# A change to a kernel

A Trainium2 kernel in Tile. Each change is traced through the code before it is run; then its result is given, and at the end why.

## The inputs

From the reference program:

~~~python
kernel_name = 'mk_recurrent_d1_jaxref_r4_bd9711'
_drawn_inputs = setup_inputs
def setup_inputs(seed: int=0):
    np.random.seed(seed)
    _w = jnp.asarray
    def _L0_attn_setup():
        import jax, jax.numpy as jnp
        import numpy as np
        BH = 32
        BW = 32
        key = jax.random.key(seed)
        k1, k2, k3, k4 = jax.random.split(key, 4)
        B, S, K, N = (2, 512, 1024, 1024)
        data = jax.random.normal(k1, (B, S, K), dtype=jnp.float32)
        weight = jax.random.normal(k2, (N, K), dtype=jnp.float32) * 0.02
        bias = jax.random.normal(k3, (N,), dtype=jnp.float32) * 0.02
        Nb, Kb = (N // BH, K // BW)
        block_on = jax.random.uniform(k4, (Nb, Kb)) < 0.3
        mask = jnp.repeat(jnp.repeat(block_on, BH, axis=0), BW, axis=1).astype(jnp.int32)
        return {'data': data, 'mask': mask, 'weight': weight, 'bias': bias}
    _L0_attn_in = _L0_attn_setup()
    def _L0_ffn_setup():
        import jax, jax.numpy as jnp
        import numpy as np
        import math
        B, S, IN, OUT = (4, 512, 1024, 1024)
        E, R, K = (8, 64, 128)
        SCALE = 64.0 / 64.0
        MULTIPLIER = 1.0
        key = jax.random.key(seed)
        ks = jax.random.split(key, 6)
        return {'x': jax.random.normal(ks[0], (B, S, IN), jnp.float32), 'W_org': jax.random.normal(ks[1], (OUT, IN), jnp.float32) * 0.02, 'lora_down': jax.random.normal(ks[2], (E, IN, R), jnp.float32) * 0.02, 'lora_up': jax.random.normal(ks[3], (E, R, OUT), jnp.float32) * 0.02, 'lora_keys': jax.random.normal(ks[4], (E, K), jnp.float32), 'Wq': jax.random.normal(ks[5], (K, IN), jnp.float32) * 0.02}
    _L0_ffn_in = _L0_ffn_setup()
    _d = {'L0_attn_data': _L0_attn_in['data'], 'L0_attn_mask': _L0_attn_in['mask'], 'L0_attn_weight': _L0_attn_in['weight'], 'L0_attn_bias': _L0_attn_in['bias'], 'L0_ffn_W_org': _L0_ffn_in['W_org'], 'L0_ffn_lora_down': _L0_ffn_in['lora_down'], 'L0_ffn_lora_up': _L0_ffn_in['lora_up'], 'L0_ffn_lora_keys': _L0_ffn_in['lora_keys'], 'L0_ffn_Wq': _L0_ffn_in['Wq']}
    _x0 = _d['L0_attn_data']
    _d['L0_attn_data'] = jax.random.normal(jax.random.fold_in(jax.random.key(seed), 1), (2, 1024, 1024), dtype=_x0.dtype)
    del _x0
    return _d
def setup_inputs(seed=0):
    import zlib
    import numpy as np
    out = dict(_drawn_inputs(seed))
    spreads = {}
    factors = {'L0_attn_bias': 8.0,
     'L0_ffn_lora_down': 8.0,
     'L0_ffn_lora_up': 8.0,
     'L0_ffn_lora_keys': 8.0,
     'L0_ffn_Wq': 8.0}
    for name, (base, spread) in spreads.items():
        noise = np.random.default_rng([zlib.crc32(name.encode()), seed]).standard_normal(out[name].shape)
        drawn = base * np.exp(spread * noise) if base else spread * noise
        out[name] = jnp.asarray(drawn.astype(out[name].dtype))
    for name, factor in factors.items():
        out[name] = (out[name] * factor).astype(out[name].dtype)
    return out
~~~

## The kernel

This version passes the check below.

~~~python
import math
from contextlib import ExitStack
import concourse.bass as bass
import concourse.tile as tile
from concourse import mybir
from concourse._compat import with_exitstack
from concourse.masks import make_identity
F32 = mybir.dt.float32
F32R = mybir.dt.float32r
BF16 = mybir.dt.bfloat16
I32 = mybir.dt.int32
AF = mybir.ActivationFunctionType
ALU = mybir.AluOpType
AX = mybir.AxisListType
P = 128
B = 2
S = 1024
D = 1024
NKT = D // P
NH = 512
NQ = 256
TPB = S // P
E_, R_, KQ = 8, 64, 128
EPS = 1e-5
@with_exitstack
def kernel_body(
    ctx: ExitStack,
    tc: tile.TileContext,
    x: bass.AP,
    xT: bass.AP,
    maskT: bass.AP,
    wT: bass.AP,
    bias: bass.AP,
    worgT: bass.AP,
    down: bass.AP,
    up: bass.AP,
    keysT: bass.AP,
    wqT: bass.AP,
    out: bass.AP,
):
    nc = tc.nc
    cpool = ctx.enter_context(tc.tile_pool(name="const", bufs=1))
    wpool = ctx.enter_context(tc.tile_pool(name="wslot", bufs=2))
    xpool = ctx.enter_context(tc.tile_pool(name="xg", bufs=2))
    cupool = ctx.enter_context(tc.tile_pool(name="cu", bufs=1))
    stash_p = ctx.enter_context(tc.tile_pool(name="stash", bufs=8))
    nat = ctx.enter_context(tc.tile_pool(name="nat", bufs=3))
    stage = ctx.enter_context(tc.tile_pool(name="stage", bufs=2))
    small = ctx.enter_context(tc.tile_pool(name="small", bufs=2))
    ps_acc = ctx.enter_context(tc.tile_pool(name="ps_acc", bufs=4, space=bass.MemoryType.PSUM))
    ps_w = ctx.enter_context(tc.tile_pool(name="ps_w", bufs=2, space=bass.MemoryType.PSUM))
    ps_s = ctx.enter_context(tc.tile_pool(name="ps_s", bufs=2, space=bass.MemoryType.PSUM))
    ident = cpool.tile([P, P], F32, name="ident")
    make_identity(nc, ident)
    ones_r = cpool.tile([P, P], F32R, name="ones_r")
    nc.vector.memset(ones_r.bitcast(F32), 1.0)
    inv_s = cpool.tile([P, 1], F32, name="inv_s")
    nc.vector.memset(inv_s, 1.0 / S)
    mhalf = cpool.tile([P, 1], F32, name="mhalf")
    nc.vector.memset(mhalf, -0.5)
    ebase = cpool.tile([P, E_], F32, name="ebase")
    nc.vector.memset(ebase, math.e)
    blockones = cpool.tile([P, P], F32, name="blockones")
    nc.vector.memset(blockones, 0.0)
    for k in range(4):
        nc.vector.memset(blockones[32 * k : 32 * (k + 1), 32 * k : 32 * (k + 1)], 1.0)
    keys_sb = cpool.tile([P, E_], F32, name="keys_sb")
    bias_bc = cpool.tile([P, D], F32, name="bias_bc")
    wq_sb = cpool.tile([P, NKT, P], F32, name="wq_sb")
    m_sb = cpool.tile([P, NKT, 32], F32, name="m_sb")
    rstd = cpool.tile([P, B * TPB], F32, name="rstd")
    acc = [cpool.tile([P, D], F32, name=f"acc{b}", tag="acc") for b in range(B)]
    xg = {}
    negm = {}
    def stats(t, xn):
        st = small.tile([P, 2, 6], F32, name="st", bufs=3)
        for h in range(2):
            nc.vector.bn_stats(st[:, h, :], xn[:, h * NH : (h + 1) * NH])
        mv = small.tile([P, 2], F32, name="mv", bufs=10)
        nc.vector.bn_aggr(mv, st)
        ve = small.tile([P, 1], F32, name="ve", bufs=3)
        nc.gpsimd.tensor_scalar(ve, mv[:, 1:2], EPS, None, ALU.add)
        r = rstd[:, t : t + 1]
        nc.gpsimd.tensor_tensor(r, ve, mhalf, ALU.pow)
        mr = small.tile([P, 1], F32, name="mr", bufs=3)
        nc.gpsimd.tensor_scalar(mr, mv[:, 0:1], r, -1.0, ALU.mult, ALU.mult)
        return mv[:, 0:1], mr
    def normed(b, i, src, dst):
        t = b * TPB + i
        mean, mr = stats(t, src)
        negm[t] = mean
        nc.scalar.activation(dst, src, AF.Identity, bias=mr, scale=rstd[:, t : t + 1])
    def nat_tile(b, i):
        t = b * TPB + i
        xn = nat.tile([P, D], F32, name="xnat", tag="nat")
        nc.sync.dma_start(xn, x[t * P : (t + 1) * P, :])
        if i == 0:
            normed(b, i, xn, acc[b])
        else:
            normed(b, i, xn, xn)
            nc.vector.tensor_tensor(acc[b], acc[b], xn, ALU.add)
    def group(b, g):
        if (b, g) not in xg:
            xg[(b, g)] = xpool.tile([P, NKT, 2, NH], F32R, name="xgrp", tag="xg")
        return xg[(b, g)]
    def tok_direct(b, i, xn):
        t = b * TPB + i
        nc.sync.dma_start(xn, x[t * P : (t + 1) * P, :])
        normed(b, i, xn, xn)
        g, j = divmod(i, 4)
        dst = group(b, g)
        cols = slice(j * P, (j + 1) * P)
        for h in range(2):
            pool, tag = ((ps_s, "ps_s"), (ps_w, "psw"))[h]
            pt = pool.tile([P, 4, P], F32, name="pt", tag=tag)
            for k in range(4):
                kt = 4 * h + k
                nc.tensor.transpose(pt[:, k, :], xn[:, kt * P : (kt + 1) * P], ident)
            hi = dst[:, 4 * h : 4 * h + 4, 0, cols]
            nc.scalar.copy(hi, pt)
            nc.vector.tensor_tensor(dst[:, 4 * h : 4 * h + 4, 1, cols], pt, hi.bitcast(F32), ALU.subtract)
    def turn_group(b, g, xs, sums):
        dst = group(b, g)
        for kt in range(NKT):
            pool, tag = ((ps_s, "ps_s"), (ps_w, "psw"))[kt % 2]
            pt = pool.tile([P, NH], F32, name="pt", tag=tag)
            for j in range(4):
                nc.tensor.transpose(pt[:, j * P : (j + 1) * P], xs[:, j, kt * P : (kt + 1) * P], ident)
            hi = dst[:, kt, 0, :]
            nc.scalar.activation(hi, pt, AF.Copy, accum_out=sums[:, kt : kt + 1])
            nc.vector.tensor_tensor(dst[:, kt, 1, :], pt, hi.bitcast(F32), ALU.subtract)
    mean_ps = {}
    def mean_row(b, g):
        mean_ps[(b, g)] = ps_s.tile([P, NH], F32, name="mean_ps", tag="ps_s")
    def mean_tile(b, i):
        t = b * TPB + i
        g, j = divmod(i, 4)
        dh = small.tile([P, P], F32R, name="dh")
        dl = small.tile([P, P], F32R, name="dl")
        nc.vector.tensor_scalar(dh, ident, negm[t], None, ALU.mult)
        nc.vector.scalar_tensor_tensor(
            dl, ident, negm[t], dh.bitcast(F32), ALU.mult, ALU.subtract
        )
        o = mean_ps[(b, g)][:, j * P : (j + 1) * P]
        nc.tensor.matmul(o, lhsT=ones_r, rhs=dh, start=True, stop=False)
        nc.tensor.matmul(o, lhsT=ones_r, rhs=dl, start=False, stop=True)
    def xprep(b, g, off, ntok):
        dst = group(b, g)
        nk = NH // ntok
        t0 = b * S + g * NH + off
        for k0 in range(0, NKT, nk):
            st = stage.tile([P, nk, ntok], F32, name="xt", tag="st", bufs=6)
            nc.sync.dma_start(
                st,
                xT[k0 * P : (k0 + nk) * P, t0 : t0 + ntok].rearrange(
                    "(k p) t -> p k t", p=P
                ),
            )
            mb = mean_ps[(b, g)][:, off : off + ntok].unsqueeze(1).to_broadcast([P, nk, ntok])
            nc.vector.tensor_tensor(st, st, mb, ALU.subtract)
            hi = dst[:, k0 : k0 + nk, 0, off : off + ntok]
            nc.scalar.copy(hi, st)
            nc.vector.tensor_tensor(
                dst[:, k0 : k0 + nk, 1, off : off + ntok], st, hi.bitcast(F32), ALU.subtract
            )
    def mask_quarter(qr, hold=None):
        s8 = small.tile([P, NKT, 8], F32, name="s8")
        for c in range(2):
            if hold is not None:
                mt = hold[:, 4 * c : 4 * c + 4, :]
            else:
                mt = nat.tile([P, 4, NQ], I32, name="mt", tag="nat")
            nc.sync.dma_start(
                mt,
                maskT[4 * c * P : 4 * (c + 1) * P, qr * NQ : (qr + 1) * NQ].rearrange("(k p) n -> p k n", p=P),
            )
            nc.vector.tensor_reduce(
                s8[:, 4 * c : 4 * c + 4, :], mt.rearrange("p k (b i) -> p k b i", i=32), AX.X, ALU.add
            )
        mp = ps_s.tile([P, NKT * 8], F32, name="mp", tag="ps_s")
        nc.tensor.matmul(mp, lhsT=blockones, rhs=s8.rearrange("p k b -> p (k b)"), start=True, stop=True)
        nc.vector.tensor_scalar(
            m_sb[:, :, 8 * qr : 8 * (qr + 1)], mp.rearrange("p (k b) -> p k b", b=8), 0.0, None, ALU.is_gt
        )
    def new_slot():
        return wpool.tile([P, NKT, 2, NH], F32R, name="slot", tag="w")
    def s_chunk(dst, h, kt):
        st = stage.tile([P, NH], F32, name="ws", tag="st", bufs=6)
        nc.sync.dma_start(st, wT[kt * P : (kt + 1) * P, h * NH : (h + 1) * NH])
        nc.vector.tensor_tensor(
            st.rearrange("p (b i) -> p b i", i=32),
            st.rearrange("p (b i) -> p b i", i=32),
            m_sb[:, kt, 16 * h : 16 * (h + 1)].unsqueeze(2).to_broadcast([P, 16, 32]),
            ALU.mult,
        )
        hi = dst[:, kt, 0, :]
        nc.scalar.copy(hi, st)
        nc.vector.tensor_tensor(dst[:, kt, 1, :], st, hi.bitcast(F32), ALU.subtract)
    def s_quarter(dst, qr, hold):
        c0 = qr * NQ
        cols = slice(c0 % NH, c0 % NH + NQ)
        for k0 in range(0, NKT, 4):
            nc.sync.dma_start(
                hold[:, k0 : k0 + 4, :],
                wT[k0 * P : (k0 + 4) * P, c0 : c0 + NQ].rearrange("(k p) n -> p k n", p=P),
            )
        for k0 in range(0, NKT, 2):
            st = hold[:, k0 : k0 + 2, :]
            for kt in range(k0, k0 + 2):
                v = hold[:, kt, :].rearrange("p (b i) -> p b i", i=32)
                nc.vector.tensor_tensor(
                    v, v, m_sb[:, kt, 8 * qr : 8 * (qr + 1)].unsqueeze(2).to_broadcast([P, 8, 32]), ALU.mult
                )
            hi = dst[:, k0 : k0 + 2, 0, cols]
            nc.scalar.copy(hi, st)
            nc.vector.tensor_tensor(dst[:, k0 : k0 + 2, 1, cols], st, hi.bitcast(F32), ALU.subtract)
    csel = {}
    def coeffs(b, sums=None):
        mp = ps_s.tile([P, NKT], F32, name="mxp", tag="ps_s")
        for kt in range(NKT):
            nc.tensor.matmul(
                mp[:, kt : kt + 1], lhsT=acc[b][:, kt * P : (kt + 1) * P], rhs=inv_s, start=True, stop=True
            )
        ms = small.tile([P, NKT], F32, name="ms")
        if sums is None:
            nc.vector.tensor_copy(ms, mp)
        else:
            nc.vector.scalar_tensor_tensor(ms, sums, 1.0 / S, mp, ALU.mult, ALU.add)
        qp = ps_s.tile([P, 1], F32, name="qp", tag="ps_s")
        for kt in range(NKT):
            nc.tensor.matmul(
                qp, lhsT=wq_sb[:, kt, :], rhs=ms[:, kt : kt + 1], start=kt == 0, stop=kt == NKT - 1
            )
        qb = small.tile([P, P], F32, name="qb", bufs=1)
        nc.vector.tensor_copy(qb, qp.to_broadcast([P, P]))
        sp = ps_s.tile([P, E_], F32, name="sp", tag="ps_s")
        nc.tensor.matmul(sp, lhsT=qb, rhs=keys_sb, start=True, stop=True)
        sc = small.tile([P, E_], F32, name="sc")
        nc.vector.tensor_scalar(sc, sp, 1.0 / math.sqrt(KQ), None, ALU.mult)
        mx = small.tile([P, 1], F32, name="mx")
        nc.vector.tensor_reduce(mx, sc, AX.X, ALU.max)
        nc.vector.tensor_scalar(sc, sc, mx, None, ALU.subtract)
        ex = small.tile([P, E_], F32, name="ex")
        nc.gpsimd.tensor_tensor(ex, ebase, sc, ALU.pow)
        sm = small.tile([P, 1], F32, name="sm")
        nc.vector.tensor_reduce(sm, ex, AX.X, ALU.add)
        rs = small.tile([P, 1], F32, name="rs")
        nc.vector.reciprocal(rs, sm)
        nc.vector.tensor_scalar(ex, ex, rs, None, ALU.mult)
        c = small.tile([P, 4], F32, name="c")
        e2 = ex.rearrange("p (j two) -> p two j", two=2)
        nc.vector.tensor_copy(c[0:64, :], e2[0:64, 0, :])
        nc.vector.tensor_copy(c[64:128, :], e2[64:128, 1, :])
        csel[b] = c
    cu = {}
    def scale_up(b, h):
        t = cupool.tile([P, 4, 2, NH], F32R, name="cut", tag="cu")
        for c in range(4):
            st = stage.tile([P, NH], F32, name="us", tag="st", bufs=6)
            nc.sync.dma_start(st, up[c * P : (c + 1) * P, h * NH : (h + 1) * NH])
            s = csel[b][:, c : c + 1]
            hi = t[:, c, 0, :]
            nc.scalar.activation(hi, st, AF.Copy, scale=s)
            nc.vector.scalar_tensor_tensor(
                t[:, c, 1, :], st, s, hi.bitcast(F32), ALU.mult, ALU.subtract
            )
        cu[(b, h)] = t
    def y_chunk(dst, b, h, kt):
        ds = stage.tile([P, 4, P], F32, name="ds", tag="st", bufs=6)
        nc.sync.dma_start(ds, down[kt])
        dhi = stage.tile([P, 4, P], F32R, name="dhi", bufs=2)
        dlo = stage.tile([P, 4, P], F32R, name="dlo", bufs=2)
        nc.scalar.copy(dhi, ds)
        nc.vector.tensor_tensor(dlo, ds, dhi.bitcast(F32), ALU.subtract)
        ws = stage.tile([P, NH], F32, name="wo", tag="st", bufs=6)
        nc.sync.dma_start(ws, worgT[kt * P : (kt + 1) * P, h * NH : (h + 1) * NH])
        u = cu[(b, h)]
        ps = ps_w.tile([P, NH], F32, name="psw", tag="psw")
        for c in range(4):
            nc.tensor.matmul(ps, lhsT=dhi[:, c, :], rhs=u[:, c, 0, :], start=c == 0, stop=False)
            nc.tensor.matmul(ps, lhsT=dhi[:, c, :], rhs=u[:, c, 1, :], start=False, stop=False)
            nc.tensor.matmul(ps, lhsT=dlo[:, c, :], rhs=u[:, c, 0, :], start=False, stop=c == 3)
        nc.vector.tensor_tensor(ws, ws, ps, ALU.add)
        hi = dst[:, kt, 0, :]
        nc.scalar.copy(hi, ws)
        nc.vector.tensor_tensor(dst[:, kt, 1, :], ws, hi.bitcast(F32), ALU.subtract)
    stash = {}
    def gemm(b, i, w, c0=0, n=NH):
        ps = ps_acc.tile([P, NH], F32, name="acc_ps", tag="acc_ps")[:, :n]
        g, j = divmod(i, 4)
        xs = xg[(b, g)]
        cols = slice(j * P, (j + 1) * P)
        wc = slice(c0, c0 + n)
        for kt in range(NKT):
            nc.tensor.matmul(ps, lhsT=xs[:, kt, 0, cols], rhs=w[:, kt, 0, wc], start=kt == 0, stop=False)
            nc.tensor.matmul(ps, lhsT=xs[:, kt, 0, cols], rhs=w[:, kt, 1, wc], start=False, stop=False)
            nc.tensor.matmul(ps, lhsT=xs[:, kt, 1, cols], rhs=w[:, kt, 0, wc], start=False, stop=kt == NKT - 1)
        return ps
    def s_evac(o, ps, b, i, c0, n):
        if b == 0:
            nc.vector.tensor_tensor(o, ps, bias_bc[:, c0 : c0 + n], ALU.add)
        else:
            t = b * TPB + i
            nc.vector.scalar_tensor_tensor(
                o, ps, rstd[:, t : t + 1], bias_bc[:, c0 : c0 + n], ALU.mult, ALU.add
            )
    def y_evac(o, ps, b, i):
        t = b * TPB + i
        nc.scalar.activation(o, ps, AF.Silu, scale=1.0 if b == 0 else rstd[:, t : t + 1])
    def quarter_tile(b, h, i, w, qr):
        if qr == 0:
            stash[(b, h, i)] = stash_p.tile([P, NH], F32, name="stash", tag="stash")
        c0 = qr * NQ
        s_evac(stash[(b, h, i)][:, c0 : c0 + NQ], gemm(b, i, w, c0, NQ), b, i, h * NH + c0, NQ)
    def phase_tile(kind, b, h, i, w, final):
        t = b * TPB + i
        if final:
            res = stage.tile([P, NH], F32, name="res", tag="res", bufs=2)
            nc.sync.dma_start(res, x[t * P : (t + 1) * P, h * NH : (h + 1) * NH])
        ps = gemm(b, i, w)
        if final:
            mine = stage.tile([P, NH], F32, name="mine", tag="g", bufs=2)
        else:
            mine = stash_p.tile([P, NH], F32, name="stash", tag="stash")
        if kind == "s":
            s_evac(mine, ps, b, i, h * NH, NH)
        else:
            y_evac(mine, ps, b, i)
        if not final:
            stash[(b, h, i)] = mine
            return
        nc.vector.tensor_tensor(mine, mine, stash[(b, h, i)], ALU.mult)
        nc.vector.tensor_tensor(res, res, mine, ALU.add)
        nc.sync.dma_start(out[t * P : (t + 1) * P, h * NH : (h + 1) * NH], res)
    def phase(kind, b, h, w, final, before):
        for i in range(TPB):
            for job in before.get(i, []):
                job()
            phase_tile(kind, b, h, i, w, final)
    J = lambda f, *a: (lambda: f(*a))
    s0 = new_slot()
    ramp = wpool.tile([P, 4, 2, D], F32, name="ramp", tag="w")
    mh = [ramp[:, q, :, :].rearrange("p a (k n) -> p (a k) n", n=NQ).bitcast(I32) for q in range(2)]
    wh = [ramp[:, 2 + q, :, :].rearrange("p a (k n) -> p (a k) n", n=NQ) for q in range(2)]
    xlate = cupool.tile([P, 4, D], F32, name="xlate", tag="cu")
    xearly = [acc[0]] + [None] * 3
    sums = small.tile([P, NKT], F32, name="sums", bufs=1)
    def early(i):
        if i > 0:
            xearly[i] = nat.tile([P, D], F32, name="xnat", tag="nat")
        tok_direct(0, i, xearly[i])
    early(0)
    mask_quarter(0, mh[0])
    s_quarter(s0, 0, wh[0])
    early(1)
    nc.sync.dma_start(bias_bc, bias.partition_broadcast(P))
    quarter_tile(0, 0, 0, s0, 0)
    early(2)
    early(3)
    quarter_tile(0, 0, 1, s0, 0)
    mask_quarter(1, mh[1])
    s_quarter(s0, 1, wh[1])
    quarter_tile(0, 0, 2, s0, 0)
    quarter_tile(0, 0, 3, s0, 0)
    for j in range(4):
        nc.sync.dma_start(xlate[:, j, :], x[(4 + j) * P : (5 + j) * P, :])
        normed(0, 4 + j, xlate[:, j, :], xlate[:, j, :])
        quarter_tile(0, 0, j, s0, 1)
    nc.sync.dma_start(wq_sb, wqT.rearrange("(k p) q -> p k q", p=P))
    nc.sync.dma_start(keys_sb, keysT)
    turn_group(0, 1, xlate, sums)
    for i in range(1, 4):
        nc.vector.tensor_tensor(acc[0], acc[0], xearly[i], ALU.add)
    y00 = new_slot()
    coeffs(0, sums)
    scale_up(0, 0)
    for i in range(4, TPB):
        phase_tile("s", 0, 0, i, s0, False)
        y_chunk(y00, 0, 0, 2 * i - 8)
        y_chunk(y00, 0, 0, 2 * i - 7)
    y01 = new_slot()
    jobs = {i: [J(y_chunk, y01, 0, 1, i)] for i in range(TPB)}
    jobs[0].insert(0, J(scale_up, 0, 1))
    jobs[1].append(J(mask_quarter, 2))
    jobs[3].append(J(mask_quarter, 3))
    phase("y", 0, 0, y00, True, jobs)
    s1 = new_slot()
    jobs = {i: [J(s_chunk, s1, 1, i), J(nat_tile, 1, i)] for i in range(TPB)}
    phase("y", 0, 1, y01, False, jobs)
    y11 = new_slot()
    jobs = {i: [J(y_chunk, y11, 1, 1, i)] for i in range(TPB)}
    jobs[0] = [J(coeffs, 1), J(scale_up, 1, 1)] + jobs[0]
    def means(b, g):
        mean_row(b, g)
        for j in range(4):
            mean_tile(b, 4 * g + j)
    jobs[4] += [J(means, 1, 0), J(xprep, 1, 0, 0, NH)]
    phase("s", 0, 1, s1, True, jobs)
    jobs = {0: [J(means, 1, 1), J(xprep, 1, 1, 0, NH)]}
    phase("s", 1, 1, s1, False, jobs)
    y10 = new_slot()
    jobs = {i: [J(y_chunk, y10, 1, 0, i)] for i in range(TPB)}
    jobs[0].insert(0, J(scale_up, 1, 0))
    phase("y", 1, 1, y11, True, jobs)
    s0 = new_slot()
    jobs = {i: [J(s_chunk, s0, 0, i)] for i in range(TPB)}
    phase("y", 1, 0, y10, False, jobs)
    phase("s", 1, 0, s0, True, {})
_ORDER = ["x", "xT", "maskT", "wT", "bias", "worgT", "down", "up", "keysT", "wqT"]
def _layout(inputs):
    import numpy as np
    a = {k: np.asarray(v) for k, v in inputs.items()}
    x = a["L0_attn_data"].reshape(B * S, D)
    down = (
        a["L0_ffn_lora_down"].transpose(0, 2, 1).reshape(4, P, NKT, P).transpose(2, 1, 0, 3)
    )
    return {
        "x": x,
        "xT": x.T,
        "maskT": a["L0_attn_mask"].T,
        "wT": a["L0_attn_weight"].T,
        "bias": a["L0_attn_bias"],
        "worgT": a["L0_ffn_W_org"].T,
        "down": down,
        "up": a["L0_ffn_lora_up"].reshape(E_ * R_, D),
        "keysT": a["L0_ffn_lora_keys"].T,
        "wqT": a["L0_ffn_Wq"].T,
    }
def kernel(**inputs):
    import numpy as np
    import concourse.bacc as bacc
    from concourse.bass_utils import run_bass_kernel_spmd
    nc = bacc.Bacc("TRN2", target_bir_lowering=False, num_devices=1, dynamic_dma_scratch_size=SCRATCH)
    arrays, args = {}, []
    laid = _layout(inputs)
    for name in _ORDER:
        v = np.ascontiguousarray(laid[name])
        arrays[f"in_{name}_dram"] = v
        args.append(
            nc.dram_tensor(f"in_{name}_dram", v.shape, mybir.dt.from_np(v.dtype), kind="ExternalInput").ap()
        )
    args.append(nc.dram_tensor("out_0_dram", (B * S, D), F32, kind="ExternalOutput").ap())
    with tile.TileContext(nc, schedule_with_timeline_sim=True) as tc:
        kernel_body(tc, *args)
    r = run_bass_kernel_spmd(nc, [arrays], core_ids=[0])
    return r.results[0]["out_0_dram"].reshape(B, S, D)
SCRATCH = 1024
~~~

## The check

Each version is built for the chip and then run in the instruction-level simulator with its race detector on. The run must end, and the outputs must be finite and agree with the reference within bounds. A version can fail by a data race, a semaphore race, a deadlock, NaN or inf, wrong values, a read of memory that it has not written, or a refusal by the build. The simulator fills memory that was never written with NaN and refuses most reads of bytes that still belong to an earlier tile. Tile gives a tile its slot at its first write; tiles of one tag take their slots in the order in which the code first writes them, while other ready work may be reordered; a deadlock over slots is found when the kernel is built.

## Change 1, to the kernel above

~~~diff
--- before.py
+++ after.py
@@ -28,7 +28,7 @@
     tc: tile.TileContext,
     x: bass.AP,
     xT: bass.AP,
-    maskT: bass.AP,
+    mask: bass.AP,
     wT: bass.AP,
     bias: bass.AP,
     worgT: bass.AP,
@@ -60,10 +60,19 @@
     nc.vector.memset(mhalf, -0.5)
     ebase = cpool.tile([P, E_], F32, name="ebase")
     nc.vector.memset(ebase, math.e)
-    blockones = cpool.tile([P, P], F32, name="blockones")
-    nc.vector.memset(blockones, 0.0)
-    for k in range(4):
-        nc.vector.memset(blockones[32 * k : 32 * (k + 1), 32 * k : 32 * (k + 1)], 1.0)
+    expand = cpool.tile([P, NKT * P], BF16, name="expand")
+    nc.vector.memset(expand, 1.0)
+    ex4 = expand.rearrange("p (kb i) -> p kb i", i=32)
+    nc.gpsimd.affine_select(
+        out=ex4, in_=ex4, compare_op=ALU.is_ge, fill=0.0, base=0,
+        pattern=[[-4, 32], [0, 32]], channel_multiplier=1,
+    )
+    nc.gpsimd.affine_select(
+        out=ex4, in_=ex4, compare_op=ALU.is_ge, fill=0.0, base=3,
+        pattern=[[4, 32], [0, 32]], channel_multiplier=-1,
+    )
+    pick4 = cpool.tile([P, 4], F32, name="pick4")
+    nc.vector.tensor_reduce(pick4, ident.rearrange("p (a j) -> p j a", j=4), AX.X, ALU.add)
     keys_sb = cpool.tile([P, E_], F32, name="keys_sb")
     bias_bc = cpool.tile([P, D], F32, name="bias_bc")
     wq_sb = cpool.tile([P, NKT, P], F32, name="wq_sb")
@@ -105,7 +114,8 @@
         return xg[(b, g)]
     def tok_direct(b, i, xn):
         t = b * TPB + i
-        nc.sync.dma_start(xn, x[t * P : (t + 1) * P, :])
+        for h in range(2):
+            nc.sync.dma_start(xn[:, h * NH : (h + 1) * NH], x[t * P : (t + 1) * P, h * NH : (h + 1) * NH])
         normed(b, i, xn, xn)
         g, j = divmod(i, 4)
         dst = group(b, g)
@@ -164,24 +174,27 @@
                 dst[:, k0 : k0 + nk, 1, off : off + ntok], st, hi.bitcast(F32), ALU.subtract
             )
     def mask_quarter(qr, hold=None):
-        s8 = small.tile([P, NKT, 8], F32, name="s8")
+        s2 = small.tile([P, 2], F32, name="s2")
         for c in range(2):
-            if hold is not None:
-                mt = hold[:, 4 * c : 4 * c + 4, :]
-            else:
-                mt = nat.tile([P, 4, NQ], I32, name="mt", tag="nat")
-            nc.sync.dma_start(
-                mt,
-                maskT[4 * c * P : 4 * (c + 1) * P, qr * NQ : (qr + 1) * NQ].rearrange("(k p) n -> p k n", p=P),
-            )
-            nc.vector.tensor_reduce(
-                s8[:, 4 * c : 4 * c + 4, :], mt.rearrange("p k (b i) -> p k b i", i=32), AX.X, ALU.add
-            )
-        mp = ps_s.tile([P, NKT * 8], F32, name="mp", tag="ps_s")
-        nc.tensor.matmul(mp, lhsT=blockones, rhs=s8.rearrange("p k b -> p (k b)"), start=True, stop=True)
-        nc.vector.tensor_scalar(
-            m_sb[:, :, 8 * qr : 8 * (qr + 1)], mp.rearrange("p (k b) -> p k b", b=8), 0.0, None, ALU.is_gt
+            mt = hold[:, c, :] if hold is not None else nat.tile([P, D], I32, name="mt", tag="nat")
+            nc.sync.dma_start(mt, mask[2 * qr + c])
+            nc.scalar.activation(mt.bitcast(F32), mt, AF.Copy, accum_out=s2[:, c : c + 1])
+        on = small.tile([P, 2], F32, name="on")
+        nc.vector.tensor_scalar(on, s2, 0.0, None, ALU.is_gt)
+        r4 = small.tile([P, 2, 4], BF16, name="r4")
+        nc.vector.tensor_tensor(
+            r4,
+            on.unsqueeze(2).to_broadcast([P, 2, 4]),
+            pick4.unsqueeze(1).to_broadcast([P, 2, 4]),
+            ALU.mult,
         )
+        mp = ps_s.tile([P, NKT, 8], F32, name="mp", tag="ps_s")
+        for kt in range(NKT):
+            nc.tensor.matmul(
+                mp[:, kt, :], lhsT=expand[:, kt * P : (kt + 1) * P],
+                rhs=r4.rearrange("p a b -> p (a b)"), start=True, stop=True,
+            )
+        nc.vector.tensor_copy(m_sb[:, :, 8 * qr : 8 * (qr + 1)], mp)
     def new_slot():
         return wpool.tile([P, NKT, 2, NH], F32R, name="slot", tag="w")
     def s_chunk(dst, h, kt):
@@ -208,7 +221,8 @@
             st = hold[:, k0 : k0 + 2, :]
             for kt in range(k0, k0 + 2):
                 v = hold[:, kt, :].rearrange("p (b i) -> p b i", i=32)
-                nc.vector.tensor_tensor(
+                eng = nc.gpsimd if qr == 1 or kt % 2 else nc.vector
+                eng.tensor_tensor(
                     v, v, m_sb[:, kt, 8 * qr : 8 * (qr + 1)].unsqueeze(2).to_broadcast([P, 8, 32]), ALU.mult
                 )
             hi = dst[:, k0 : k0 + 2, 0, cols]
@@ -340,7 +354,7 @@
     J = lambda f, *a: (lambda: f(*a))
     s0 = new_slot()
     ramp = wpool.tile([P, 4, 2, D], F32, name="ramp", tag="w")
-    mh = [ramp[:, q, :, :].rearrange("p a (k n) -> p (a k) n", n=NQ).bitcast(I32) for q in range(2)]
+    mh = [ramp[:, q, :, :].bitcast(I32) for q in range(2)]
     wh = [ramp[:, 2 + q, :, :].rearrange("p a (k n) -> p (a k) n", n=NQ) for q in range(2)]
     xlate = cupool.tile([P, 4, D], F32, name="xlate", tag="cu")
     xearly = [acc[0]] + [None] * 3
@@ -353,9 +367,9 @@
     mask_quarter(0, mh[0])
     s_quarter(s0, 0, wh[0])
     early(1)
+    early(2)
     nc.sync.dma_start(bias_bc, bias.partition_broadcast(P))
     quarter_tile(0, 0, 0, s0, 0)
-    early(2)
     early(3)
     quarter_tile(0, 0, 1, s0, 0)
     mask_quarter(1, mh[1])
@@ -406,18 +420,19 @@
     jobs = {i: [J(s_chunk, s0, 0, i)] for i in range(TPB)}
     phase("y", 1, 0, y10, False, jobs)
     phase("s", 1, 0, s0, True, {})
-_ORDER = ["x", "xT", "maskT", "wT", "bias", "worgT", "down", "up", "keysT", "wqT"]
+_ORDER = ["x", "xT", "mask", "wT", "bias", "worgT", "down", "up", "keysT", "wqT"]
 def _layout(inputs):
     import numpy as np
     a = {k: np.asarray(v) for k, v in inputs.items()}
     x = a["L0_attn_data"].reshape(B * S, D)
+    mask = a["L0_attn_mask"].reshape(8, 4, 32, 32, 32).transpose(0, 3, 1, 2, 4).reshape(8, P, D)
     down = (
         a["L0_ffn_lora_down"].transpose(0, 2, 1).reshape(4, P, NKT, P).transpose(2, 1, 0, 3)
     )
     return {
         "x": x,
         "xT": x.T,
-        "maskT": a["L0_attn_mask"].T,
+        "mask": mask,
         "wT": a["L0_attn_weight"].T,
         "bias": a["L0_attn_bias"],
         "worgT": a["L0_ffn_W_org"].T,
~~~

### Trace

1. The hunks, in order.
 - `maskT` becomes `mask` in the signature.
 - `blockones` goes. `expand` [128, 1024] BF16, two `affine_select` calls on GpSimd, and `pick4` [128, 4] F32 come in, all in `const`.
 - `tok_direct` loads `xn` by two half-row DMAs.
 - `mask_quarter` is rewritten: `s2`, `on`, `r4` (BF16) in `small`, a ScalarE sum in place of the VectorE reduce, and eight matmuls into `mp` (tag `ps_s`).
 - `s_quarter` sends some mask multiplies to GpSimd.
 - `mh` is a plain [P, 2, D] int32 view of `ramp[:, q]`.
 - `early(2)` moves ahead of the bias DMA and the first `quarter_tile`.
 - `_ORDER` and `_layout` supply the permuted mask.

2. Does `expand` hold the intended pattern? The memset puts 1.0 everywhere; `ex4` has axes (kb, i). The first select keeps values with p − 4·kb ≥ 0, the second those with 3 − p + 4·kb ≥ 0. At kb = 0 rows 0..3 survive, at kb = 17 rows 68..71, at kb = 31 rows 124..127. So `expand[p, 32·kb+i]` is 1 exactly when p // 4 = kb. The selects run in place on one tile, on SBUF, and Tile orders memset, select, select as dependencies. All bytes are written by the memset before being read.

3. Does `pick4` read a finished `ident`? `make_identity(nc, ident)` stands earlier and Tile carries the dependency. The view "p (a j) -> p j a" reduces over a = 0..31, so `pick4[p, j]` is 1 when p % 4 = j. The output is fp32, so no low-precision reduction arises.

4. Does the host layout agree? The mask is [n, k], split as n = (o, nb, ni) of 8, 4, 32 and k = (kb, ki) of 32, 32. Axes (0, 3, 1, 2, 4) give (o, kb, nb, ni, ki), reshaped to [8, 128, 1024], with partition 4·kb + nb and the 1024 elements of one 32×32 block in the row. `mask[2 * qr + c]` covers the n blocks 8·qr + 4·c + nb: for qr = 0, c = 0 blocks 0..3; for qr = 3, c = 1, o = 7, blocks 28..31. The DRAM slice is [128, 1024], equal in shape to `mt`. `_ORDER` puts `mask` in the third position, where the body receives it.

5. Is the in-place activation sound? The line is `nc.scalar.activation(mt.bitcast(F32), mt, AF.Copy, accum_out=s2[:, c : c + 1])`. Both views are 4 bytes per element over the same addresses, so each element is replaced only by its own result. The Trainium skill's ScalarE page gives fp32 internal compute and an accumulator output that adds results along the free dimension; counts up to 1024 are exact. Whether the accumulator starts afresh is shown by the unchanged `turn_group`, whose `sums` columns are also never cleared and feed `coeffs`. Columns 0 and 1 of `s2` are both written before `tensor_scalar(on, s2, ...)`. `mt` is not read again afterwards, so fp32 bits left there harm nothing.

6. Does the matmul deliver the right block flags? `r4[p, c, j]` = on[p, c]·pick4[p, j], exact 0 or 1 in BF16. Output row m of trip kt sums over p with p // 4 = 4·kt + m // 32 and p % 4 = j, leaving one term: on[4·kb + j, c]. Trip kt = 0, m = 0 gives kb = 0; kt = 3, m = 70 gives kb = 14; kt = 7, m = 127 gives kb = 31. The column 4·c + j is n block 8·qr + 4·c + j. That is `m_sb[:, kt, 8*qr + ...]`, as `s_quarter` and `s_chunk` index it.

7. Do eight `start=True` groups in one bank damage one another? `mp` is 64 fp32, 256 bytes, in one bank. The skill's PSUM page says `first_mm` clears bits, not data, over the bank. Each group has a single matmul and occupies disjoint columns, so none accumulates later. Both operands are BF16 and the output is fp32. The copy to `m_sb` reads all 64 columns after all eight. GpSimd does not touch PSUM here.

8. Could the GpSimd multiplies in `s_quarter` be illegal or unordered? `v` and `m_sb` are both SBUF fp32, and each is read and written on the same partitions. For qr = 0, kt = 0 is VectorE and kt = 1 GpSimd; for qr = 1 all eight are GpSimd. The ScalarE `copy(hi, st)` reads both kt slices of `hold`, and Tile tracks both writers. Consecutive Pool multiplies touch disjoint kt ranges.

9. Are the `ramp` views disjoint? `mh[q]` uses ramp[:, q], `wh[q]` ramp[:, 2+q]; each is 8 KiB per partition. `hold[:, c, :]` for c = 0, 1 fills the 8 KiB of `mh[q]`. The `ramp` tile is still first written by the mask DMA, `s0` next, and `y00` waits for the release after the last `wh[1]` read. The order of first writes for tag `w` is unchanged.

10. Can moving `early(2)` exhaust slots? `xearly[1..3]` take the three `nat` slots whatever the order, and no other `nat` tile is first written until `mask_quarter(2)`, after the adds into `acc[0]`. `quarter_tile` uses `ps_acc`, while `tok_direct` uses `ps_s` and `psw`, released by its own copies. No cycle appears. The half-row DMAs together cover all 1024 columns, and `bn_stats` and `activation` wait for them.

11. Space, in bytes per partition with 32-byte padding. Before: const 15,040; wslot 65,536; xg 65,536; cu 16,384; stash 16,384; nat 12,288; stage 28,672; small 4,256; total 224,096. Changes: +2,048 − 512 for `expand`, +32 for `pick4`, −512 for `s8`, +192 for `s2`, `on`, `r4` at two slots each. New total 225,344. The skill's SBUF page gives 224 KiB active, 229,376, and `SCRATCH = 1024` leaves 228,352. About 3,000 bytes remain.

12. Weighing. No step found a fault. The riskiest new access is the in-place int32-to-fp32 activation with its accumulator, closed by equal element size and by `on` reading `s2` only after both columns exist. What remains is a builder objection to a new operand form, for which no line gives evidence. The forecast is a pass.

Verdict before the run: it passes the check (chance of passing: 88 in 100).

### Result

The version passed the check.

## Why change 1 passed

A near version read memory that it had not written, or went out of bounds:

~~~text
RuntimeError: Attempt to read data for sbuf tensor bias_bc_108 (id: 14) accessed memory that's uninitialized
~~~

From that version to this one:

~~~diff
--- before.py
+++ after.py
@@ -368,8 +368,8 @@
     s_quarter(s0, 0, wh[0])
     early(1)
+    early(2)
+    nc.sync.dma_start(bias_bc, bias.partition_broadcast(P))
     quarter_tile(0, 0, 0, s0, 0)
-    early(2)
     early(3)
-    nc.sync.dma_start(bias_bc, bias.partition_broadcast(P))
     quarter_tile(0, 0, 1, s0, 0)
     mask_quarter(1, mh[1])
~~~

The place most easily broken is the reordered ramp sequence. `quarter_tile(0, 0, 0, s0, 0)` calls `s_evac` with `b == 0`, and that adds `bias_bc[:, c0 : c0 + n]`, columns 0 to 255 of `bias_bc`. The only writer of `bias_bc` is `nc.sync.dma_start(bias_bc, bias.partition_broadcast(P))`. Change 1 moves `early(2)` above that DMA but leaves the DMA ahead of the first `quarter_tile`, so the write is traced before the read and Tile makes the read wait.

The near version puts the DMA after `early(3)`, behind `quarter_tile(0, 0, 0, s0, 0)`. The read is then traced with no earlier write, and nothing obliges it to wait for a DMA that comes later. The message names `bias_bc_108` as uninitialized; it does not name the reading instruction, which is likely the `tensor_tensor` of `s_evac` in that first call.

The deciding rule is Tile's, with the message agreeing: dependencies follow the order in which the code writes and reads, so a tile's writer must stand in the code before its first reader. The kernel before change 1 was protected by the same order.

The new mask path also holds: `expand` (p // 4 = kb) and `pick4` (p % 4 = nb) together select partition 4·kb + nb, the host layout puts that block there, and `mp` holds eight single-matmul groups on disjoint columns.

On a chip. No chip run of this version is shown, and a pass in the simulator leaves that open.

The trace in hindsight. The forecast was right. Steps 2 to 6 decided the mask path; recounting gives kb = 14 for kt = 3 and m = 70, and n blocks 28..31 for qr = 3, c = 1. Step 11's total of 225,344 bytes also recounts, with 3,008 left under 228,352.

Step 10 examined the reorder for `nat` slots and PSUM tags only; it never asked whether `bias_bc` is written before `quarter_tile` reads it, which is what the near version got wrong. Step 5's accumulator start rested on `turn_group`, and step 12 left a builder objection open; the pass settles both for the build and simulator only.

To carry over. When calls in an unrolled prologue are reordered around a one-time load, list every tile each moved or crossed call reads inside its helpers, and confirm the load of that tile still stands before the first reader.
